# A change to a kernel

A Trainium2 kernel in raw Bass. Each change is traced through the code before it is run; then its result is given, and at the end why.

## The inputs

From the reference program:

~~~python
kernel_name = 'mk_sandwich_d2_jaxref_r8_be8f3e'
~~~

The reference program's inputs, by name, type and shape:

~~~text
L0_attn_x: float32 [4, 1024, 128]
L0_attn_Wqkv: float32 [384, 128]
L0_attn_Wout: float32 [128, 128]
L0_ffn_w_ln1: float32 [128]
L0_ffn_Wq: float32 [128, 1024]
L0_ffn_Wkva: float32 [128, 48]
L0_ffn_Wkvb: float32 [16, 512]
L0_ffn_Wo: float32 [1024, 128]
L0_ffn_w_ln2: float32 [128]
L0_ffn_Wgate: float32 [128, 8]
L0_ffn_expert_bias: float32 [8]
L0_ffn_Wg: float32 [8, 128, 64]
L0_ffn_Wu: float32 [8, 128, 64]
L0_ffn_Wd: float32 [8, 64, 128]
L0_ffn_sWg: float32 [1, 128, 64]
L0_ffn_sWu: float32 [1, 128, 64]
L0_ffn_sWd: float32 [1, 64, 128]
L1_attn_w_qkv: float32 [128, 384]
L1_ffn_U1: float32 [128, 32]
L1_ffn_V1: float32 [32, 512]
L1_ffn_b1: float32 [512]
L1_ffn_U2: float32 [512, 32]
L1_ffn_V2: float32 [32, 128]
L1_ffn_b2: float32 [128]
~~~

## The kernel

This version passes the check below. Parts that the changes do not touch are left out, as marked.

~~~python
from contextlib import ExitStack
import concourse.bass as bass
from concourse import mybir
import numpy as np
P = 128
F32 = mybir.dt.float32
BF16 = mybir.dt.bfloat16
ALU = mybir.AluOpType
ACT = mybir.ActivationFunctionType
AX_X = mybir.AxisListType.X
BATCH, T, C = 4, 1024, 128
TOK = BATCH * T
TILES = TOK // P
CH = 512
CT = CH // P
HALVES = T // CH
KB = T // P
HEADS, QUAD = 16, 4
NQ = HEADS // QUAD
ITEMS = BATCH * NQ
UNIT = CH
ROWS_P = (KB * (KB + 1) // 2) * P // UNIT
UNITS = ROWS_P * QUAD
VW = 32
EPS = 1e-5
BASE = 1
NEG = -1e30
QTERM = (0, 0, 0, 1, 1, 2)
KTERM = (0, 1, 2, 0, 1, 0)
LAT, ROPE, MD = 16, 32, 48
EXPERTS, TOPK, INNER = 8, 2, 64
PAIRS = EXPERTS // 2
# ... lines 33 to 35 left out
    units = []
    for g in range(ROWS_P):
        segs = []
        for off, (k, q) in enumerate(blocks[4 * g:4 * g + 4]):
# ... lines 40 to 43 left out
        units.append([tuple(s) for s in segs])
# ... lines 45 to 48 left out
    units = []
    for g in range(ROWS_P):
        segs = []
        for off, (q, k) in enumerate(blocks[4 * g:4 * g + 4]):
# ... lines 53 to 56 left out
        units.append([tuple(s) for s in segs])
    return units
S_UNITS = key_major_units()
M_UNITS = query_major_units()
def build(nc, ins, consts, out):
    stack = ExitStack()
    with stack:
# ... lines 64 to 66 left out
        def sem(name):
            phase_sems.append(nc.alloc_semaphore(name=name))
            nc.sync.sem_inc(phase_sems[-1], BASE)
            return phase_sems[-1]
# ... lines 71 to 76 left out
        def wait_alone(eng, semaphore, value, *others):
            pairs = [(x, v + BASE if isinstance(v, int) else eng.to_reg(v + BASE))
                     for x, v in ((semaphore, value), *others)]
            eng.wait_ge(semaphore, BASE + 1)
            for x, v in pairs:
                eng.wait_ge(x, v)
        q8_d = scratch("q8_d", [ITEMS, 2, 3, 8, 2, T], BF16)
        k8_d = scratch("k8_d", [ITEMS, 2, 3, 8, 2, T], BF16)
        v8_d = scratch("v8_d", [TOK, HEADS * VW])
        qm_d = scratch("qm_d", [ITEMS, 3, MD, QUAD, T], BF16)
        vm_d = scratch("vm_d", [TOK, VW])
        mx_d = scratch("mx_d", [ITEMS, 3, QUAD, T], BF16)
        o_d = scratch("o_d", [ITEMS, P, T])
# ... lines 90 to 94 left out
        zero_f = sb("zero_f", [P, P])
# ... lines 96 to 101 left out
        ps = stack.enter_context(nc.psum_tensor("ps", [P, 8, UNIT], F32))
        pmax = sb("pmax", [P, QUAD, KB, 2])
        mx_sb = sb("mx_sb", [P, 2, QUAD * KB])
        MR = QUAD * KB
        mx_turned = sb("mx_turned", [P, MR])
        m_parts = sb("m_parts", [P, 2, 3, MR], BF16)
        m_rest = sb("m_rest", [P, MR])
        o_sb = sb("o_sb", [P, 1, T])
        kterm_d = [scratch(f"kterm{c}_d", [BATCH, 2 * MD, T], BF16) for c in range(3)]
        NB = 4
        q_buf = sb("q_buf", [P, NB, 3 * QUAD * T], BF16)
        k_buf = sb("k_buf", [P, NB, 3 * T], BF16)
        v_buf = sb("v_buf", [P, NB, KB * QUAD * VW])
# ... lines 115 to 139 left out
            def _(sp):
                sp.dma_start(x_res[:, :, :], ins["x"].rearrange("b (t p) c -> p (b t) c", p=P)).then_inc(ld_w, 16)
                for n, w in w_sb.items():
                    sp.dma_start(w[tuple(slice(None) for _ in w.shape)], consts[n]).then_inc(ld_w, 16)
                sp.wait_ge(ld_w, 16 * (1 + len(w_sb)) + BASE)
# ... lines 145 to 172 left out
            def _(dve):
                dve.wait_ge(fold_mm, 1 + BASE)
                for half in range(2):
                    for qd in range(2):
                        nc.vector.tensor_copy(
                            wabs[:, half, qd, :, :],
                            ps[:, 0, (half * 8 + qd * 4) * LAT:(half * 8 + qd * 4 + 4) * LAT]
                            .rearrange("p (h r) -> p r h", h=QUAD))
                dve.wait_ge(fold_mm, 2 + BASE)
                nc.vector.tensor_copy(wout_m[:, 0, :], ps[:, 1, 0:C])
                nc.vector.tensor_copy(wout_m[:, 1, :], ps[:, 2, 0:C])
# ... lines 184 to 251 left out
        def run_chunks(eng, body, front=(), rest=None):
# ... lines 253 to 306 left out
                def _(pool):
                    with pool.Fori(0, BATCH) as b:
                        for u in range(2):
                            norm.inverse(pool, b, u)
                        for u in range(2):
                            for s in range(2):
                                pool.wait_ge(s_p2, 4 * b + 2 * u + s + 1 + BASE)
                                nc.gpsimd.tensor_tensor(parts[:, u, s, 2, :], rest[:, u, s, :], parts[:, u, s, 1, :],
                                                        ALU.subtract).then_inc(s_p3, 1)
# ... lines 316 to 368 left out
        def attention(name, scale, latent, has_max, clip):
            S_BANKS, M_BANKS = (4, 2) if has_max else (6, 0)
# ... lines 371 to 383 left out
            s_s = sem(nm + "_s")
            s_e = sem(nm + "_e")
            s_clip = sem(nm + "_clip")
            s_sel = sem(nm + "_sel")
            s_pv = sem(nm + "_pv")
            s_oc = sem(nm + "_oc")
            s_ost = sem(nm + "_ost")
            s_m = sem(nm + "_m")
            s_mr = sem(nm + "_mr")
            s_pm = sem(nm + "_pm")
            s_mT = sem(nm + "_mT")
            s_m1 = sem(nm + "_m1")
            s_m2 = sem(nm + "_m2")
            s_m3 = sem(nm + "_m3")
            s_m4 = sem(nm + "_m4")
            s_mst = sem(nm + "_mst")
            s_one = sem(nm + "_one")
            s_oneld = [sem(nm + f"_oneld{h}") for h in range(2)]
            s_pi = sem(nm + "_pi")
# ... lines 403 to 416 left out
            def slot(i, off=0):
                return (i + off) % NB
            def uses(b, i, off=0):
                return b + (i + off) // NB + 1
            def run_items(eng, item, first=None, rest=None):
                if first is not None:
                    first()
                item(0, 0, 0)
                with eng.Fori(0, BATCH - 1) as b:
                    for i in range(1, NQ + 1):
                        item(b, i, None)
                for i in range(1, NQ):
                    item(BATCH - 1, i, (BATCH - 1) * NQ + i)
                if rest is not None:
                    rest()
            def count_of(eng, b, i):
                if isinstance(b, int):
                    return b * NQ + i
                count = eng.alloc_register()
                eng.reg_mov(count, b * NQ + i)
                return eng.snap(count, donate=True, min_val=i, max_val=(BATCH - 2) * NQ + i)
            with nc.Block() as block:
                @block.sync
                def _(sp):
# ... lines 441 to 518 left out
                    def item(b, i, last):
                        n = b * NQ + i
                        if last is None or last + 2 < ITEMS:
                            sp.wait_ge(s_s, UNITS * n + BASE)
                            load(b, i, 2)
                        if last != 0:
                            store(n - 1)
                        if has_max and (last is None or last + 1 < ITEMS):
                            maxima(b, i, 1)
                    def store(n):
                        sp.wait_ge(s_oc, n + 1 + BASE)
                        sp.dma_start(o_d[bass.ds(n, 1), :, :].rearrange("n p t -> (n p) t"), o_sb[:, 0, :])\
                            .then_inc(s_ost, 16)
# ... lines 532 to 534 left out
                def _(pe):
                    def score_unit(n, i, t):
                        g, j = divmod(t, QUAD)
                        bank = s_bank0 + t % S_BANKS
                        s = slot(i)
                        pe.wait_ge(s_e, UNITS * n + t + 1 + BASE)
                        for k, q0, nq, off in S_UNITS[g]:
                            o = ps[:, bank, off * P:(off + nq) * P]
                            if latent:
                                for c in range(3):
                                    mm = nc.tensor.matmul(o, ks[0:97, s, c, k * P:(k + 1) * P],
                                                          qs[0:97, s, c, j, q0 * P:(q0 + nq) * P],
                                                          start=(c == 0), stop=(c == 2))
                            else:
                                mm = nc.tensor.matmul(o, qs[:, s, 1, j // 2, k * P:(k + 1) * P],
# ... lines 550 to 552 left out
                    def max_unit(m, b, i, off, k):
# ... lines 554 to 559 left out
                        bank = m_bank0 + k % M_BANKS
                        for q, k0, nk, o_, _ in M_UNITS[g]:
                            o = ps[:, bank, o_ * P:(o_ + nk) * P]
                            has_diag = k0 + nk - 1 == q
                            if latent:
                                mm = nc.tensor.matmul(o, qs[0:96, s, 0, j, q * P:(q + 1) * P],
                                                      ks[0:96, s, 0, k0 * P:(k0 + nk) * P],
                                                      start=True, stop=not has_diag, skip_group_check=True)
                            else:
                                mm = nc.tensor.matmul(o, qs[:, s, 0, j, q * P:(q + 1) * P],
                                                      qs[:, s, 1, j // 2, k0 * P:(k0 + nk) * P],
                                                      start=True, stop=not has_diag, skip_group_check=True)
                            if has_diag:
                                mm = nc.tensor.matmul(ps[:, bank, (o_ + nk - 1) * P:(o_ + nk) * P],
                                                      ident_bf[:, :], causal_bf[:, :], start=False, stop=True,
                                                      skip_group_check=True)
                        mm.then_inc(s_m, 1)
                    def value_row(n, i, g):
# ... lines 578 to 584 left out
                        for k, q0, nq, off in S_UNITS[g]:
                            for bank, lo, hi in ((0, 0, 4), (1, 4, 8)):
# ... lines 587 to 589 left out
                                for j in range(QUAD):
                                    v = vs[:, s, k, 0:VW] if latent else vs[:, s, k, j * VW:(j + 1) * VW]
                                    mm = nc.tensor.matmul(
# ... lines 593 to 595 left out
                                        skip_group_check=True)
                        mm.then_inc(s_pv, 1)
                    def first():
# ... lines 599 to 610 left out
                    def item(b, i, last):
# ... lines 612 to 627 left out
                def _(act):
                    def item(b, i, last):
                        n = b * NQ + i
                        for t in range(UNITS):
                            g, j = divmod(t, QUAD)
                            act.wait_ge(s_s, UNITS * n + t + 1 + BASE)
                            if j == 0:
                                act.wait_ge(s_pv, ROWS_P * n + g + 1 + BASE)
                            nc.scalar.activation(pr_buf[:, (g % PRING) * QUAD + j, :],
                                                 ps[:, s_bank0 + t % S_BANKS, :], ACT.Exp, scale=scale)\
                                .then_inc(s_e, 1)
                    run_items(act, item, lambda: act.sem_inc(s_e, S_BANKS))
                @block.gpsimd
                def _(pool):
                    def item(b, i, last):
                        n = b * NQ + i
                        for t in range(UNITS):
                            g, j = divmod(t, QUAD)
                            for k, q0, nq, off in diag[g]:
                                if clip:
                                    wait_alone(pool, s_clip, UNITS * n + t + 1)
                                else:
                                    wait_alone(pool, s_e, UNITS * n + t + 1 + S_BANKS)
                                blk = pr_buf[:, (g % PRING) * QUAD + j, off * P:(off + 1) * P]
                                nc.gpsimd.affine_select(out=blk, in_=blk, compare_op=ALU.is_ge, fill=0.0, base=0,
                                                        pattern=[[1, P]], channel_multiplier=-1).then_inc(s_sel, 1)
                    if has_max and not latent:
                        nc.gpsimd.memset(minus_one, -1.0).then_inc(s_one, 1)
# ... lines 656 to 659 left out
                def _(dve):
                    def reduce_unit(m, i, off, k):
                        j, g = divmod(k, ROWS_P)
                        n = m + off
                        dve.wait_ge(s_m, UNITS * n + k + 1 + BASE)
                        if k == 0:
                            dve.wait_ge(s_pm, n + BASE)
                        bank = m_bank0 + k % M_BANKS
# ... lines 668 to 670 left out
                        r.then_inc(s_mr, 1)
                        if k == UNITS - 1:
                            dve.wait_ge(s_mr, UNITS * (n + 1) + M_BANKS + BASE)
                            if not (isinstance(n, int) and n == 0):
                                dve.wait_ge(s_mT, n + BASE)
                            nc.vector.tensor_reduce(mx_sb[:, (i + off) % 2, :],
                                                    pmax[:, :, :, :].rearrange("p j q a -> p (j q) a"),
                                                    AX_X, ALU.max).then_inc(s_pm, 1)
                    def split_maxima(m, i, off):
                        n = m + off
                        mp = m_parts[:, (i + off) % 2, :, :]
                        dve.wait_ge(s_pm, n + 1 + BASE)
                        dve.wait_ge(s_m4, n + BASE)
                        nc.vector.transpose(mx_turned[:, :], mx_sb[:, (i + off) % 2, :]).then_inc(s_mT, 1)
                        dve.wait_ge(s_mT, n + 1 + BASE)
                        dve.wait_ge(s_mst, 16 * (P // MR) * n + BASE)
                        nc.vector.tensor_copy(mp[:, 0, :], mx_turned[:, :]).then_inc(s_m1, 1)
                        dve.wait_ge(s_m1, n + 1 + BASE)
                        nc.vector.tensor_tensor(m_rest[:, :], mx_turned[:, :], mp[:, 0, :], ALU.subtract)\
                            .then_inc(s_m2, 1)
                        dve.wait_ge(s_m2, n + 1 + BASE)
                        nc.vector.tensor_copy(mp[:, 1, :], m_rest[:, :]).then_inc(s_m3, 1)
                        dve.wait_ge(s_m3, n + 1 + BASE)
                        nc.vector.tensor_tensor(mp[:, 2, :], m_rest[:, :], mp[:, 1, :], ALU.subtract)\
                            .then_inc(s_m4, 1)
                    def first():
                        if not latent:
                            clear(dve, (0, 1), s_clear[0])
                        if has_max:
                            dve.sem_inc(s_mr, M_BANKS)
                            nc.vector.memset(pmax[:, :, :, :], -3.0e38).then_inc(s_pi, 1)
                            if latent:
                                nc.vector.memset(ks[96:97, :, :, :], -1.0).then_inc(s_one, 1)
                            dve.wait_ge(s_pi, 1 + BASE)
                            for k in range(UNITS):
                                reduce_unit(0, 0, 0, k)
                            split_maxima(0, 0, 0)
                            for k in range(LEAD):
                                reduce_unit(0, 0, 1, k)
                    def copy_outputs(n):
                        dve.wait_ge(s_pv, ROWS_P * (n + 1) + PRING + BASE)
                        dve.wait_ge(s_ost, 16 * n + BASE)
                        nc.vector.tensor_copy(o_sb[:, 0, :].rearrange("p (a t) -> p a t", a=2),
                                              ps[:, o_bank:o_bank + 2, :]).then_inc(s_oc, 1)
                    def item(b, i, last):
                        n = count_of(dve, b, i)
                        for t in range(UNITS):
                            g, j = divmod(t, QUAD)
                            if clip:
                                dve.wait_ge(s_e, UNITS * n + t + 1 + S_BANKS + BASE)
                                p = pr_buf[:, (g % PRING) * QUAD + j, :]
                                nc.vector.tensor_scalar(p, p, float(np.exp(-10.0)), float(np.exp(10.0)),
                                                        ALU.max, ALU.min).then_inc(s_clip, 1)
                            if has_max:
                                for off, k in m_events(t, last):
                                    reduce_unit(n, i, off, k)
                                if t == UNITS - LEAD + 1 and (last is None or last + 1 < ITEMS):
                                    split_maxima(n, i, 1)
# ... lines 729 to 734 stand in the diff
            oT = work(2, NQ, CH)
            rden = work(2, CT, HEADS)
            on = work(2, CT, C)
            onT = work(2, CH)
            y = work(2, CT, C)
            s_ld = [sem(f"{name}_ld{u}") for u in range(2)]
            s_T = sem(name + "_T")
            s_rd = sem(name + "_rd")
            s_on = sem(name + "_on")
            s_T2 = sem(name + "_T2")
            s_c2 = sem(name + "_c2")
            s_y = sem(name + "_y")
            s_yc = sem(name + "_yc")
            s_res = sem(name + "_res")
            banks = (0, 1, 6, 7)
            with nc.Block() as block:
                @block.sync
                def _(sp):
                    def load(b, u, ahead):
                        sp.wait_ge(s_T, 8 * b + 4 * u + 1 + BASE)
                        sp.dma_start(oT[:, u, :, :],
                                     o_d[bass.ds(b * NQ, NQ), :, u * CH:(u + 1) * CH]
                                     .rearrange("n p t -> p n t")).then_inc(s_ld[u], 16)
                    run_chunks(sp, load)
                @block.tensor
                def _(pe):
                    pe.sem_inc(s_T, CT + 1)
                    if wo is not None:
                        pe.sem_inc(s_T2, 2)
                    def turn_outputs(b, u):
                        pe.wait_ge(s_ld[u], 16 * (b + 1) + BASE)
# ... lines 766 to 787 left out
                def _(act):
                    def body(b, u, ahead):
                        act.wait_ge(s_T2, 2 * b + u + 3 + BASE)
                        act.wait_ge(s_y, 2 * b + BASE)
                        nc.scalar.activation(onT[:, u, :], ps[:, 2 + u, :], ACT.Copy).then_inc(s_c2, 1)
                        act.wait_ge(s_y, 2 * b + u + 1 + BASE)
                        act.wait_ge(s_res, 2 * b + u + 1 + BASE)
                        nc.scalar.activation(y[:, u, :, :].rearrange("p a b -> p (a b)"), ps[:, 4 + u, :],
                                             ACT.Copy).then_inc(s_yc, 1)
                    if wo is not None:
                        run_chunks(act, body)
                @block.gpsimd
                def _(pool):
                    run_chunks(pool, lambda b, u, ahead: norm.inverse(pool, b, u))
                @block.vector
                def _(dve):
                    dve.sem_inc(s_on, CT)
                    dve.sem_inc(s_res, 2)
# ... lines 806 to 836 left out
                    def add(b, u):
# ... lines 838 to 843 left out
        def project_latent():
# ... lines 845 to 850 left out
            JOBS = 7
# ... lines 852 to 854 left out
            rest = work(JOBS, CH)
# ... lines 856 to 880 left out
            def behind(u, j, d):
                at = u * JOBS + j - d
# ... lines 883 to 886 left out
            with nc.Block() as block:
                @block.vector
                def _(dve):
# ... lines 890 to 900 left out
                    def third_part(b, u, j):
                        n, r, rows, rot = job(b, u, j)
# ... lines 903 to 905 left out
                    def jobs(b, u, ahead):
# ... lines 907 to 911 left out
                        for j in range(JOBS):
                            n, r, rows, rot = job(b, u, j)
# ... lines 914 to 934 left out
                def _(pool):
# ... lines 936 to 938 left out
                    def first_rest(b, u, j):
                        n, r, rows, rot = job(b, u, j)
# ... lines 941 to 1083 left out
                def _(sp):
                    def load(b, u, ahead):
                        sp.wait_ge(s_T, 8 * b + 4 * u + 1 + BASE)
                        sp.dma_start(oT[:, u, :, :],
                                     o_d[bass.ds(b * NQ, NQ), :, u * CH:(u + 1) * CH]
                                     .rearrange("n p t -> p n t")).then_inc(s_ld[u], 16)
                        sp.wait_ge(s_x2, 2 * b + u + 1 + BASE)
                        sp.dma_start(xx[:, u, :, :],
                                     xx_d[bass.ds(b * T + u * CH, CH), :].rearrange("(t p) c -> p t c", p=P))\
                            .then_inc(s_xx[u], 16)
                    run_chunks(sp, load)
# ... lines 1095 to 1126 left out
                def _(act):
                    def body(b, u, ahead):
                        for half in range(2):
                            act.wait_ge(s_T2, 4 * b + 2 * u + half + 4 + BASE)
                            act.wait_ge(s_y, 2 * b + BASE)
                            nc.scalar.activation(onT[:, u, half, :], ps[:, 2 + 2 * u + half, :], ACT.Copy)\
                                .then_inc(s_c2, 1)
                    run_chunks(act, body)
# ... lines 1135 to 1158 left out
        def experts():
# ... lines 1160 to 1163 left out
            GP = PAIRS + 1
# ... lines 1165 to 1198 left out
            with nc.Block() as block:
# ... lines 1200 to 1240 left out
                def _(pool):
                    pool.sem_inc(rms.s_go, 1)
                    def front(b):
                        for u in range(2):
                            rms.inverse(pool, b, u)
                    def body(b, following):
                        if following is not None:
                            front(following)
                        for u in range(2):
                            norm.inverse(pool, b, u)
                    run_sequences(pool, body, front)
                @block.tensor
                def _(pe):
# ... lines 1254 to 1278 left out
                    def body(b, following):
# ... lines 1280 to 1296 left out
                        for u in range(2):
# ... lines 1298 to 1300 left out
                            for t in range(CT):
                                for j in range(GP):
                                    rows = P if j < PAIRS else INNER
# ... lines 1304 to 1311 left out
                def _(dve):
                    dve.sem_inc(s_h, 2)
                    def gate(b, u):
# ... lines 1315 to 1319 left out
                        pr = prob[:, u, :, :]
# ... lines 1321 to 1358 left out
                    def body(b, following):
                        for u in range(2):
                            dve.wait_ge(s_z, 2 * b + BASE)
                            for j in range(GP):
                                n = 2 * GP * b + GP * u + j
                                rows = P if j < PAIRS else INNER
# ... lines 1365 to 1389 left out
        def low_rank_ffn():
# ... lines 1391 to 1412 left out
            with nc.Block() as block:
                @block.vector
                def _(dve):
# ... lines 1416 to 1423 left out
                    def body(b, u, ahead):
# ... lines 1425 to 1436 left out
                        nc.vector.tensor_tensor(tiles_of(x_res, b, u), tiles_of(x_res, b, u), y[:, u, :, :],
                                                ALU.add).then_inc(s_res, 1)
                    run_chunks(dve, body, (front, lambda b, u: front(0, 1)))
                @block.gpsimd
                def _(pool):
                    def body(b, u, ahead):
                        if not isinstance(b, int):
                            norm.inverse(pool, b + 1, u)
                        norm2.inverse(pool, b, u)
                    run_chunks(pool, body, (lambda b, u: norm.inverse(pool, 0, 0),
                                            lambda b, u: norm.inverse(pool, 0, 1)))
                @block.tensor
                def _(pe):
                    pe.sem_inc(s_h, FB + 1)
                    pe.sem_inc(s_y, 2)
# ... lines 1452 to 1479 left out
                def _(act):
                    act.sem_inc(s_gl, FB)
                    def copy_turned(b, u):
                        act.wait_ge(s_T, 2 * b + u + 1 + BASE)
                        act.wait_ge(s_h, FB * (2 * b + u) + 1 + BASE)
                        nc.scalar.activation(xnT[:, u, :], ps[:, u, :], ACT.Copy).then_inc(s_xT, 1)
                    def body(b, u, ahead):
                        act.wait_ge(s_y, 2 * b + u + 1 + BASE)
                        for f in range(FB):
                            act.wait_ge(s_h, FB * (2 * b + u + 1) + f + 2 + BASE)
                            nc.scalar.activation(hT[:, u, f, :], ps[:, h_bank0 + f, :], ACT.Gelu_apprx_tanh,
                                                 bias=w_sb["b1"][:, f:f + 1]).then_inc(s_gl, 1)
                        if ahead is not None:
                            copy_turned(*ahead)
                    run_chunks(act, body, (copy_turned,))
                @block.sync
                def _(sp):
                    def body(b, u, ahead):
                        sp.wait_ge(s_res, 2 * b + u + 1 + BASE)
                        sp.dma_start(out.rearrange("b (t p) c -> p (b t) c", p=P)
                                     [:, bass.ds((b * HALVES + u) * CT, CT), :],
                                     tiles_of(x_res, b, u)).then_inc(s_st[u], 16)
                    run_chunks(sp, body)
                    for u in range(2):
                        sp.wait_ge(s_st[u], 16 * BATCH + BASE)
# ... lines 1505 to 1511 stand in the diff
        project_latent()
        end_phase()
        attention("am", 0.125, latent=True, has_max=True, clip=False)
        end_phase()
        finish_latent()
        end_phase()
        experts()
# ... lines 1519 to 1525 stand in the diff
        low_rank_ffn()
        end_phase()
def lay_out(inputs):
    a = {k: np.asarray(v) for k, v in inputs.items()}
    f = np.float32
    order = np.arange(C).reshape(NQ, 2, 2, 8).transpose(0, 2, 3, 1).reshape(-1)
    w0, w1 = a["L0_attn_Wqkv"].T, a["L1_attn_w_qkv"]
    c = {
        "wq0": w0[:, 0:C][:, order], "wk0": w0[:, C:2 * C][:, order], "wv0": w0[:, 2 * C:],
        "wq1": w1[:, 0:C][:, order], "wk1": w1[:, C:2 * C][:, order], "wv1": w1[:, 2 * C:],
        "wout0": a["L0_attn_Wout"].T,
    }
    wq = a["L0_ffn_Wq"].reshape(C, HEADS, 64)
    c["wq_nope"] = wq[:, :, 0:32].transpose(2, 1, 0)
    rope = wq[:, :, 32:].reshape(C, NQ, QUAD, 32).transpose(0, 1, 3, 2)
    swap = np.arange(32).reshape(16, 2)[:, ::-1].reshape(-1)
    c["wq_rope"] = rope.reshape(C, NQ, P)
    c["wq_rope_sw"] = rope[:, :, swap].reshape(C, NQ, P)
    c["wkva"] = a["L0_ffn_Wkva"]
    c["wkva_sw"] = np.concatenate([a["L0_ffn_Wkva"][:, 0:LAT], a["L0_ffn_Wkva"][:, LAT + swap]], axis=1)
    wkvb = a["L0_ffn_Wkvb"].reshape(LAT, HEADS, 32)
    z = np.zeros((32, HEADS, P), f)
    for h in range(HEADS):
        z[:, h, (h % 8) * LAT:(h % 8 + 1) * LAT] = wkvb[:, h].T
# ... lines 1550 to 1554 left out
    c["bias"] = np.broadcast_to(a["L0_ffn_expert_bias"], (P, EXPERTS))
# ... lines 1556 to 1586 left out
~~~

## The check

Each version is built for the chip and then run in the instruction-level simulator with its race detector on. The run must end, and the outputs must be finite and agree with the reference within bounds. A version can fail by a data race, a semaphore race, a deadlock, NaN or inf, wrong values, a read of memory that it has not written, or a refusal by the build. The simulator fills memory that was never written with NaN and refuses most reads of bytes that still belong to an earlier tile.

## Change 1, to the kernel above

~~~diff
--- before.py
+++ after.py
@@ -729,6 +729,355 @@
                             if t == QUAD - 1 and last != 0:
                                 copy_outputs(n - 1)
                     run_items(dve, item, first, lambda: copy_outputs(ITEMS - 1))
+        def attention8(name, scale, has_max, clip):
+            PAIRS_I = 2 * ROWS_P
+            NSB = 2 if has_max else 3
+            LEAD = 3
+            PLAG, PRING = 2, 4
+            assert NQ % PRING == 0
+            o_bank, s_bank0, m_bank0, M_BANKS = 0, 2, 6, 2
+            DIMS = 48
+            KROWS = DIMS + 3 if has_max else DIMS
+            n_loads = 2 * (6 + 3) + 1
+            qs = q_buf[:, :, 0:2 * T].rearrange("p n (a t) -> p n a t", a=2)
+            ks = q_buf[:, :, 2 * T:4 * T].rearrange("p n (a t) -> p n a t", a=2)
+            vs = v_buf[:, :, :].rearrange("p n (k w) -> p n k w", k=KB)
+            spare = k_buf[:, :, :].rearrange("p n t -> p (n t)").bitcast(F32)
+            o_two = spare[:, 0:2 * T].rearrange("p (a t) -> p a t", a=2)
+            mask_f = spare[:, 2 * T:2 * T + CH]
+            minus_one = spare[0:3, 2 * T + CH:2 * T + 3 * CH].bitcast(BF16)[:, 0:2 * T]
+            ring = q_buf[:, 0:2, 4 * T:12 * T].bitcast(F32).rearrange("p n (u t) -> p n u t", t=UNIT)
+            def units(i, g, j, cnt=1):
+                at = ((ROWS_P * i + g) % PRING) * QUAD + j
+                return ring[:, at // 8, at % 8:at % 8 + cnt, :]
+            nm = name
+            s_ld = [sem(f"{nm}_ld{s}") for s in range(NB)]
+            s_mrow = [sem(f"{nm}_mrow{s}") for s in range(NB)]
+            s_s = sem(nm + "_s")
+            s_e = sem(nm + "_e")
+            s_clip = sem(nm + "_clip")
+            s_sel = sem(nm + "_sel")
+            s_pv = sem(nm + "_pv")
+            s_oc = sem(nm + "_oc")
+            s_ost = [sem(nm + f"_ost{a}") for a in range(2)]
+            s_m = sem(nm + "_m")
+            s_mr = sem(nm + "_mr")
+            s_pm = sem(nm + "_pm")
+            s_mT = sem(nm + "_mT")
+            s_m1 = sem(nm + "_m1")
+            s_m2 = sem(nm + "_m2")
+            s_m3 = sem(nm + "_m3")
+            s_m4 = sem(nm + "_m4")
+            s_mst = sem(nm + "_mst")
+            s_one = sem(nm + "_one")
+            s_oneld = sem(nm + "_oneld")
+            s_pi = sem(nm + "_pi")
+            diag = [[s for s in unit if s[0] == s[1]] for unit in S_UNITS]
+            diags_before = [sum(2 * len(d) for d in diag[:g]) for g in range(ROWS_P + 1)]
+            DIAGS = diags_before[-1]
+            def slot(i, off=0):
+                return (i + off) % NB
+            def uses(b, i, off=0):
+                return b + (i + off) // NB + 1
+            def run_items(eng, item, first=None, rest=None):
+                if first is not None:
+                    first()
+                item(0, 0, 0)
+                with eng.Fori(0, BATCH - 1) as b:
+                    for i in range(1, NQ + 1):
+                        item(b, i, None)
+                for i in range(1, NQ):
+                    item(BATCH - 1, i, (BATCH - 1) * NQ + i)
+                if rest is not None:
+                    rest()
+            def count_of(eng, b, i):
+                if isinstance(b, int):
+                    return b * NQ + i
+                count = eng.alloc_register()
+                eng.reg_mov(count, b * NQ + i)
+                return eng.snap(count, donate=True, min_val=i, max_val=(BATCH - 2) * NQ + i)
+            def max_row(g, last):
+                off, r = divmod(g + LEAD, ROWS_P)
+                if last is not None and last + 1 + off >= ITEMS:
+                    return None
+                return 1 + off, r
+            with nc.Block() as block:
+                @block.sync
+                def _(sp):
+                    def load(b, i, off):
+                        s = slot(i, off)
+                        n = b * NQ + i + off
+                        seq = b + (i + off) // NQ
+                        quad = (i + off) % NQ
+                        for pr in range(2):
+                            for t in range(6):
+                                sp.dma_start(qs[64 * pr + 8 * t:64 * pr + 8 * t + 8, s, :, :],
+                                             q8_d[bass.ds(n, 1), pr, QTERM[t], :, :, :]
+                                             .rearrange("n d h t -> (n d) h t")).then_inc(s_ld[s], 16)
+                            for t0, cnt in ((0, 3), (3, 2), (5, 1)):
+                                sp.dma_start(
+                                    ks[64 * pr + 8 * t0:64 * pr + 8 * (t0 + cnt), s, :, :],
+                                    k8_d[bass.ds(n, 1), pr, 0:cnt, :, :, :]
+                                    .rearrange("n c d h t -> (n c d) h t")).then_inc(s_ld[s], 16)
+                        sp.dma_start(vs[:, s, :, :],
+                                     v8_d[bass.ds(seq * T, T), quad * QUAD * VW:(quad + 1) * QUAD * VW]
+                                     .rearrange("(k p) w -> p k w", p=P)).then_inc(s_ld[s], 16)
+                    def maxima(b, i, off):
+                        n = b * NQ + i + off
+                        s = slot(i, off)
+                        sp.wait_ge(s_m4, n + 1 + BASE)
+                        for a in range(P // MR):
+                            sp.dma_start(mx_d[bass.ds(n, 1), :, :, :]
+                                         .rearrange("n c h (k a q) -> a (n h k) c q", a=P // MR, q=MR)[a],
+                                         m_parts[MR * a:MR * (a + 1), (i + off) % 2, :, :]).then_inc(s_mst, 16)
+                        sp.wait_ge(s_mst, 16 * (P // MR) * (n + 1) + BASE)
+                        for pr in range(2):
+                            sp.dma_start(qs[64 * pr + DIMS:64 * pr + KROWS, s, :, :],
+                                         mx_d[bass.ds(n, 1), :, :, :]
+                                         .rearrange("n c (a r) t -> (n c) a r t", r=2)[:, :, pr, :])\
+                                .then_inc(s_mrow[s], 16)
+                    def first():
+                        load(0, 0, 0)
+                        load(0, 0, 1)
+                        if has_max:
+                            sp.wait_ge(s_one, 1 + BASE)
+                            for s in range(NB):
+                                for pr in range(2):
+                                    sp.dma_start(ks[64 * pr + DIMS:64 * pr + KROWS, s, :, :],
+                                                 minus_one.rearrange("p (a t) -> p a t", a=2))\
+                                        .then_inc(s_oneld, 16)
+                            maxima(0, 0, 0)
+                    def item(b, i, last):
+                        n = b * NQ + i
+                        if last is None or last + 2 < ITEMS:
+                            sp.wait_ge(s_s, PAIRS_I * n + BASE)
+                            load(b, i, 2)
+                        if last != 0:
+                            store(b, i - 1)
+                        if has_max and (last is None or last + 1 < ITEMS):
+                            maxima(b, i, 1)
+                    def store(b, i):
+                        n = b * NQ + i
+                        sp.wait_ge(s_oc, n + 1 + BASE)
+                        sp.dma_start(o_d[bass.ds(n, 1), :, :].rearrange("n p t -> (n p) t"), o_two[:, i % 2, :])\
+                            .then_inc(s_ost[i % 2], 16)
+                    run_items(sp, item, first, lambda: store(BATCH - 1, NQ - 1))
+                    for a in range(2):
+                        sp.wait_ge(s_ost[a], 16 * ITEMS // 2 + BASE)
+                @block.tensor
+                def _(pe):
+                    def score_pair(n, i, g, p):
+                        t = 2 * g + p
+                        bank = s_bank0 + 2 * (t % NSB)
+                        s = slot(i)
+                        wait_alone(pe, s_e, PAIRS_I * n + t + 1)
+                        for k, q0, nq, off in S_UNITS[g]:
+                            for pr in range(2):
+                                rows = slice(64 * pr, 64 * pr + KROWS)
+                                mm = nc.tensor.matmul(ps[:, bank + pr, off * P:(off + nq) * P],
+                                                      ks[rows, s, p, k * P:(k + 1) * P],
+                                                      qs[rows, s, p, q0 * P:(q0 + nq) * P],
+                                                      start=True, stop=True)
+                        mm.then_inc(s_s, 1)
+                    def max_unit(m, b, i, off, g, j):
+                        n = m + off
+                        s = slot(i, off)
+                        p, pr = divmod(j, 2)
+                        rows = slice(64 * pr, 64 * pr + DIMS)
+                        if g == 0 and j == 0:
+                            pe.wait_ge(s_ld[s], 16 * n_loads * uses(b, i, off) + BASE)
+                        wait_alone(pe, s_mr, UNITS * n + QUAD * g + j + 1)
+                        for q, k0, nk, o_, _ in M_UNITS[g]:
+                            mm = nc.tensor.matmul(ps[:, m_bank0 + j % M_BANKS, o_ * P:(o_ + nk) * P],
+                                                  qs[rows, s, p, q * P:(q + 1) * P],
+                                                  ks[rows, s, p, k0 * P:(k0 + nk) * P],
+                                                  start=True, stop=True)
+                        mm.then_inc(s_m, 1)
+                    def value_row(n, i, g, part=None):
+                        s = slot(i)
+                        if part != 1:
+                            if clip:
+                                pe.wait_ge(s_clip, PAIRS_I * n + 2 * (g + 1) + BASE)
+                            else:
+                                pe.wait_ge(s_e, PAIRS_I * n + 2 * (g + 1) + NSB + BASE)
+                            pe.wait_ge(s_sel, DIAGS * n + diags_before[g + 1] + BASE)
+                            if g == 0:
+                                pe.wait_ge(s_oc, n + BASE)
+                        for k, q0, nq, off in S_UNITS[g]:
+                            for bank, lo, hi in ((0, 0, 4), (1, 4, 8)):
+                                a, z = max(q0, lo), min(q0 + nq, hi)
+                                if a >= z:
+                                    continue
+                                for j in range(QUAD):
+                                    mm = nc.tensor.matmul(
+                                        ps[VW * j:VW * (j + 1), o_bank + bank, (a - lo) * P:(z - lo) * P],
+                                        vs[:, s, k, j * VW:(j + 1) * VW],
+                                        units(i, g, j)[:, 0, (off + a - q0) * P:(off + z - q0) * P],
+                                        start=(k == 0), stop=(k == hi - 1), tile_position=(0, VW * j),
+                                        skip_group_check=True)
+                        mm.then_inc(s_pv, 1)
+                    def max_units(n, b, i, off, g, which):
+                        for j in which:
+                            max_unit(n, b, i, off, g, j)
+                    def first():
+                        pe.sem_inc(s_pv, PRING)
+                        if has_max:
+                            for g in range(ROWS_P):
+                                max_units(0, 0, 0, 0, g, range(QUAD))
+                            for g in range(LEAD):
+                                max_units(0, 0, 0, 1, g, range(QUAD))
+                            pe.wait_ge(s_oneld, 16 * 2 * NB + BASE)
+                    def item(b, i, last):
+                        s = slot(i)
+                        n = count_of(pe, b, i)
+                        if has_max:
+                            pe.wait_ge(s_mrow[s], 16 * 2 * uses(b, i) + BASE)
+                        pe.wait_ge(s_ld[s], 16 * n_loads * uses(b, i) + BASE)
+                        for g in range(ROWS_P):
+                            ahead = max_row(g, last) if has_max else None
+                            score_pair(n, i, g, 0)
+                            if ahead is not None:
+                                max_units(n, b, i, *ahead, (0, 1))
+                            score_pair(n, i, g, 1)
+                            if g >= PLAG:
+                                value_row(n, i, g - PLAG)
+                            elif last != 0:
+                                value_row(n - 1, i - 1, g - PLAG + ROWS_P)
+                            if ahead is not None:
+                                max_units(n, b, i, *ahead, (2, 3))
+                    def rest():
+                        for g in range(ROWS_P - PLAG, ROWS_P):
+                            value_row(ITEMS - 1, ITEMS - 1, g)
+                    run_items(pe, item, first, rest)
+                @block.scalar
+                def _(act):
+                    def copy_outputs(b, i):
+                        n, half = b * NQ + i, i % 2
+                        act.wait_ge(s_pv, ROWS_P * (n + 1) + PRING + BASE)
+                        act.wait_ge(s_ost[half], 16 * (2 * b + i // 2) + BASE)
+                        nc.scalar.activation(o_two[:, half, :].rearrange("p (a t) -> p a t", a=2),
+                                             ps[:, o_bank:o_bank + 2, :], ACT.Copy).then_inc(s_oc, 1)
+                    def item(b, i, last):
+                        n = b * NQ + i
+                        for g in range(ROWS_P):
+                            for p in range(2):
+                                t = 2 * g + p
+                                bank = s_bank0 + 2 * (t % NSB)
+                                act.wait_ge(s_s, PAIRS_I * n + t + 1 + BASE)
+                                if p == 0:
+                                    act.wait_ge(s_pv, ROWS_P * n + g + 1 + BASE)
+                                nc.scalar.activation(units(i, g, 2 * p, 2), ps[:, bank:bank + 2, :],
+                                                     ACT.Exp, scale=scale).then_inc(s_e, 1)
+                                if has_max and g == PLAG and p == 0 and last != 0:
+                                    copy_outputs(b, i - 1)
+                    def first():
+                        act.sem_inc(s_e, NSB)
+                    run_items(act, item, first, (lambda: copy_outputs(BATCH - 1, NQ - 1)) if has_max else None)
+                @block.gpsimd
+                def _(pool):
+                    def split_maxima(n, half):
+                        mp = m_parts[:, half, :, :]
+                        wait_alone(pool, s_mT, n + 1, (s_mst, 16 * (P // MR) * n))
+                        nc.gpsimd.tensor_copy(mp[:, 0, :], mx_turned[:, :]).then_inc(s_m1, 1)
+                        wait_alone(pool, s_m1, n + 1)
+                        nc.gpsimd.tensor_tensor(m_rest[:, :], mx_turned[:, :], mp[:, 0, :], ALU.subtract)\
+                            .then_inc(s_m2, 1)
+                        wait_alone(pool, s_m2, n + 1)
+                        nc.gpsimd.tensor_copy(mp[:, 1, :], m_rest[:, :]).then_inc(s_m3, 1)
+                        wait_alone(pool, s_m3, n + 1)
+                        nc.gpsimd.tensor_tensor(mp[:, 2, :], m_rest[:, :], mp[:, 1, :], ALU.subtract)\
+                            .then_inc(s_m4, 1)
+                    def item(b, i, last):
+                        n = b * NQ + i
+                        for g in range(ROWS_P):
+                            for p in range(2):
+                                for k, q0, nq, off in diag[g]:
+                                    if clip:
+                                        wait_alone(pool, s_clip, PAIRS_I * n + 2 * g + p + 1)
+                                    else:
+                                        wait_alone(pool, s_e, PAIRS_I * n + 2 * g + p + 1 + NSB)
+                                    blk = units(i, g, 2 * p, 2)[:, :, off * P:(off + 1) * P]
+                                    nc.gpsimd.affine_select(out=blk, in_=blk, compare_op=ALU.is_ge, fill=0.0, base=0,
+                                                            pattern=[[0, 2], [1, P]], channel_multiplier=-1)\
+                                        .then_inc(s_sel, 1)
+                            if has_max and g == ROWS_P - LEAD and (last is None or last + 1 < ITEMS):
+                                split_maxima(n + 1, (i + 1) % 2)
+                    def first():
+                        if has_max:
+                            nc.gpsimd.memset(minus_one, -1.0).then_inc(s_one, 1)
+                            nc.gpsimd.memset(mask_f[:, 0:CH - P], 0.0).then_inc(s_one, 1)
+                            nc.gpsimd.tensor_copy(mask_f[:, CH - P:], zero_f[:, :]).then_inc(s_one, 1)
+                            split_maxima(0, 0)
+                    run_items(pool, item, first)
+                @block.vector
+                def _(dve):
+                    def reduce_unit(m, i, off, g, j):
+                        n = m + off
+                        if g == 0 and j == 0:
+                            wait_alone(dve, s_m, UNITS * n + 1, (s_pm, n))
+                        else:
+                            wait_alone(dve, s_m, UNITS * n + QUAD * g + j + 1)
+                        bank = m_bank0 + j % M_BANKS
+                        for q, k0, nk, o_, part in M_UNITS[g]:
+                            sc = ps[:, bank, o_ * P:(o_ + nk) * P]
+                            mx = pmax[:, j, q, part:part + 1]
+                            if k0 + nk - 1 == q:
+                                r = nc.vector.tensor_tensor_reduce(
+                                    out=sc, in0=sc, in1=mask_f[:, (4 - nk) * P:], scale=1.0,
+                                    scalar=-3.0e38, op0=ALU.add, op1=ALU.max, accum_out=mx)
+                            else:
+                                r = nc.vector.tensor_reduce(mx, sc, AX_X, ALU.max)
+                        r.then_inc(s_mr, 1)
+                    def gather_maxima(m, i, off):
+                        n = m + off
+                        dve.wait_ge(s_mr, UNITS * (n + 1) + M_BANKS + BASE)
+                        if not (isinstance(n, int) and n == 0):
+                            dve.wait_ge(s_mT, n + BASE)
+                        nc.vector.tensor_reduce(mx_sb[:, (i + off) % 2, :],
+                                                pmax[:, :, :, :].rearrange("p j q a -> p (j q) a"),
+                                                AX_X, ALU.max).then_inc(s_pm, 1)
+                        dve.wait_ge(s_pm, n + 1 + BASE)
+                        dve.wait_ge(s_m4, n + BASE)
+                        nc.vector.transpose(mx_turned[:, :], mx_sb[:, (i + off) % 2, :]).then_inc(s_mT, 1)
+                    def first():
+                        if has_max:
+                            dve.sem_inc(s_mr, M_BANKS)
+                            nc.vector.memset(pmax[:, :, :, :], -3.0e38).then_inc(s_pi, 1)
+                            dve.wait_ge(s_pi, 1 + BASE)
+                            dve.wait_ge(s_one, 3 + BASE)
+                            for g in range(ROWS_P):
+                                for j in range(QUAD):
+                                    reduce_unit(0, 0, 0, g, j)
+                            gather_maxima(0, 0, 0)
+                            for g in range(LEAD):
+                                for j in range(QUAD):
+                                    reduce_unit(0, 0, 1, g, j)
+                    def copy_outputs(b, i):
+                        n, half = b * NQ + i, i % 2
+                        dve.wait_ge(s_pv, ROWS_P * (n + 1) + PRING + BASE)
+                        dve.wait_ge(s_ost[half], 16 * (2 * b + i // 2) + BASE)
+                        nc.vector.tensor_copy(o_two[:, half, :].rearrange("p (a t) -> p a t", a=2),
+                                              ps[:, o_bank:o_bank + 2, :]).then_inc(s_oc, 1)
+                    def item(b, i, last):
+                        n = count_of(dve, b, i)
+                        for g in range(ROWS_P):
+                            ahead = max_row(g, last) if has_max else None
+                            if clip:
+                                for p in range(2):
+                                    two = units(i, g, 2 * p, 2)
+                                    dve.wait_ge(s_e, PAIRS_I * n + 2 * g + p + 1 + NSB + BASE)
+                                    nc.vector.tensor_scalar(two, two,
+                                                            float(np.exp(-10.0)), float(np.exp(10.0)),
+                                                            ALU.max, ALU.min).then_inc(s_clip, 1)
+                                    if g == PLAG and p == 0 and last != 0:
+                                        copy_outputs(b, i - 1)
+                            if ahead is not None:
+                                off, r = ahead
+                                for j in range(QUAD):
+                                    reduce_unit(n, i, off, r, j)
+                                if r == ROWS_P - 1:
+                                    gather_maxima(n, i, off)
+                    run_items(dve, item, first, (lambda: copy_outputs(BATCH - 1, NQ - 1)) if clip else None)
         def finish_heads8(name, wo):
             area_at[0] = 0
             norm = Norm(name + "ln")
@@ -1505,7 +1854,7 @@
         end_phase()
         project_heads8("p0", w_sb["wq0"][:, :], w_sb["wk0"][:, :], w_sb["wv0"][:, :])
         end_phase()
-        attention("a0", 8.0 ** -0.5, latent=False, has_max=False, clip=True)
+        attention8("a0", 8.0 ** -0.5, has_max=False, clip=True)
         end_phase()
         finish_heads8("f0", w_sb["wout0"][:, :])
         end_phase()
@@ -1519,7 +1868,7 @@
         end_phase()
         project_heads8("p1", w_sb["wq1"][:, :], w_sb["wk1"][:, :], w_sb["wv1"][:, :])
         end_phase()
-        attention("a1", 8.0 ** -0.5, latent=False, has_max=True, clip=False)
+        attention8("a1", 8.0 ** -0.5, has_max=True, clip=False)
         end_phase()
         finish_heads8("f1", None)
         end_phase()
~~~

### Trace

1. Hunks in order.
   - Hunk 1 adds `attention8`. It lays `qs`, `ks` and `ring` over `q_buf`, `vs` over `v_buf`, and `o_two`, `mask_f`, `minus_one` over `k_buf`. PSUM: output banks 0-1, scores from 2, maxima in 6-7. It has its own set of semaphores and five engine programs.
   - Hunk 2 moves phase a0 (clip, no maxima) to it.
   - Hunk 3 moves a1 (maxima, no clip) to it.

2. Space. Blocks are 8·9/2 = 36, so `ROWS_P` = 9, `UNITS` = 36, `PAIRS_I` = 18. A `q_buf` slot is 12288 bf16: `qs` takes 0:2048, `ks` 2048:4096, and the ring 4096:12288 of slots 0 and 1. That is 4096 fp32, or 8 units per slot, 16 in all = `PRING`·`QUAD`. `at` for a pair starts at an even number, so `at % 8 + 2` never passes 8. `spare` is 6144 fp32: `o_two` 0:2048, `mask_f` 2048:2560, `minus_one` 2560:3584 (2048 bf16). All are disjoint, and no buffer is added.

3. Ring index and unrolled loops. Do the rows agree across items? `(9*i+g) % 4` at i=4 gives 36%4 = 0, as at i=0. In `rest`, i=15 gives 135%4 = 3, as i=3 does (27%4). `slot(15)` = 3. They agree.

4. Loads. `n_loads` is 2·9+1 = 19: six q copies and three k copies per `pr`, and one v. Rows 8·6 = 48 = `DIMS`. `QTERM` pairs with k groups 0,1,2 / 0,1 / 0, which is `KTERM`. Is the head right? `wq0` is permuted by `reshape(NQ,2,2,8).transpose(0,2,3,1)`, so the head within a quad is 2·a+r with r outermost. The load puts r in `pr` and a in the free dim, `divmod(j,2)` reads it so, and maxima use `"(a r) t"`. Exp writes units 2p, 2p+1 from banks `bank`, `bank+1`; `value_row` uses v column j. Consistent.

5. Does `load(b, i, 2)` overwrite a slot in use? At n it replaces item n-2, after `s_s` ≥ 18n+BASE. The last value rows of n-2 are issued in PE item n-1 at g=0,1, before the last score of n-1. The Trainium skill's TensorE page says matmuls complete in program order, so that `s_s` covers them. Maxima rows of n+1 replace n-3, already covered. Max units read rows 0:48 only, while these DMAs write 48:51.

6. Score banks. `s_e` holds BASE+NSB+exps; the wait is 18n+t+1+BASE, so exps ≥ 18n+t+1-NSB, the previous user of that bank pair. 18 divides by 3 and by 2, so `t % NSB` continues across items. With NSB=3 banks are 2-7 and no max unit runs; with NSB=2 they are 2-5, apart from 6-7.

7. Row tiles. Matmuls at partitions 0 and 64 can run together; the PSUM page warns that different row tiles must not share a bank at once. In `score_pair` pr 0 writes `bank`, pr 1 `bank + 1`. In `max_unit` `pr = j % 2` and the bank is 6 + j%2. Value rows use all rows and only banks 0-1. No bank is shared between row tiles.

8. Output accumulation. `start=(k == 0)` falls in rows 0 and 1, once for each of banks 0 and 1, per quadrant j. Later k accumulate. `g == 0` waits `s_oc` ≥ n+BASE, the evacuation of n-1.

9. Ring reuse. `s_pv` starts at PRING = 4. Exp of row R needs rows done ≥ R+1-4, so row R-4 is consumed. Could PE block? `value_row` R-2 follows scores R; exp R-2 needs value R-6. No cycle. Diagonals: two selects per diagonal, matching `sum(2 * len(d))`; DIAGS = 16. Clip, then select, then PE: pool waits `s_clip` and PE waits both.

10. Copying out. In a0, DVE copies n-1 at g=2, p=0, after clip of pair 4. PE issues rows 7, 8 of n-1 at g=0,1 before `value_row(n, 0)` at g=2, so they finish without the copy. Exp pair 4 needs rows done ≥ 9n-1, met. In a1 ACT does the same after its exp. `s_ost[half]` is required at 16·(2b+i//2): n=0 gives 0, n=2 gives 16, n=15 gives 16·7. One semaphore per half, final wait 16·8, so no two in-flight stores share one.

11. Maxima counts. `s_mr` = BASE+2+reductions; PE waits for k+1, so k-2 has been reduced in bank k%2. `max_row`: g=0..5 gives offset 1, rows 3..8; g=6..8 gives offset 2, rows 0..2; `first` supplies item 0 whole and rows 0-2 of item 1. The last items: last=14, g=6 gives 16 ≥ 16, None; last=15 is None throughout. PE and DVE both call the same function.

12. Deadlock around the split? DVE gathers n+1 at g=5, r=8. PE reaches that after value row 3. Pool waits for `s_mT` only after the selects of row 6, so selects up to 3 are available. SP waits `s_m4` after `load` of n+2, and PE needs that load at g=6; it was issued at SP item n's head. `store(n-1)` needs the early copy. No cycle closes. `first`: loads 0 and 1 precede the wait on `s_one`; pool increments it before `split_maxima(0, 0)`.

13. Split buffers. The DVE transpose waits `s_m4` ≥ n, so `mx_turned` is free. Pool waits all 64·n of `s_mst` before rewriting `m_parts`; each pool step waits on its predecessor. The DMA pair through `mx_d` is split by a full `s_mst` wait, as the DMA page demands. `s_mrow`: two DMAs per use, wait 32·uses.

14. First writes. `ks` rows 48:51 of four slots come from `minus_one`; PE waits 128 on `s_oneld` for 8 DMAs. DVE waits `s_one` 3, covering both halves of `mask_f`. SP waits 1: could another increment satisfy it? The minus_one memset is first of three on the same pool queue, which the PSUM page calls strict FIFO.

15. Is the mask right? `mask_f`'s last block is `zero_f`, filled in lines left out. If it were plain zeros, the maximum would only include future keys of the diagonal block; the shift cancels in softmax unless it is huge. If it holds the causal fill, it is exact. `mask_f[:, (4-nk)*P:]` has nk·128 columns, its last block on the diagonal.

16. Legality. `tensor_tensor_reduce` takes one PSUM input and one SBUF input and writes fp32 to PSUM, within the VectorE rules. The builder's handling of its arguments is not shown. Pool touches only SBUF: `ring`, `mx_turned`, `m_parts`, `m_rest`, `mask_f`, `minus_one`, `zero_f`. `pattern=[[0, 2], [1, P]]` matches [P, 2, P]. `wait_alone` first asks BASE+1, and every call has n+1 or more as its target, so it never asks more than the real wait.

17. Nothing found fails. The riskiest new access is ACT's exp into a ring row that PE may still read, closed by `act.wait_ge(s_pv, ROWS_P * n + g + 1 + BASE)` with PRING preloaded. What remains is the contents of `zero_f` and the builder's view of the masked reduce. The forecast is a pass.

Verdict before the run: it passes the check (chance of passing: 77 in 100).

### Result

The version passed the check. It also gave the right result on a Trainium2 chip.

## Why change 1 passed

A near version failed with a semaphore race:

~~~text
SemaphoreRace: DVE (I-4179) waits for semaphore $114 a0_ost >= 33, which can be met by SP (I-755) (incremented it to 33) and also by SP (I-819) (incremented it to 49): on hardware the wait may pass after either.
~~~

From that version to this one (the hunks that bear on the fault; 2 others are left out):

~~~diff
--- before.py
+++ after.py
@@ -761,5 +760,5 @@
             s_pv = sem(nm + "_pv")
             s_oc = sem(nm + "_oc")
-            s_ost = sem(nm + "_ost")
+            s_ost = [sem(nm + f"_ost{a}") for a in range(2)]
             s_m = sem(nm + "_m")
             s_mr = sem(nm + "_mr")
@@ -839,5 +838,4 @@
                                 .then_inc(s_mrow[s], 16)
                     def first():
-                        sp.sem_inc(s_ost, 16)
                         load(0, 0, 0)
                         load(0, 0, 1)
@@ -856,13 +854,15 @@
                             load(b, i, 2)
                         if last != 0:
-                            store(n - 1, (i + 1) % 2)
+                            store(b, i - 1)
                         if has_max and (last is None or last + 1 < ITEMS):
                             maxima(b, i, 1)
-                    def store(n, half):
+                    def store(b, i):
+                        n = b * NQ + i
                         sp.wait_ge(s_oc, n + 1 + BASE)
-                        sp.dma_start(o_d[bass.ds(n, 1), :, :].rearrange("n p t -> (n p) t"), o_two[:, half, :])\
-                            .then_inc(s_ost, 16)
-                    run_items(sp, item, first, lambda: store(ITEMS - 1, 1))
-                    sp.wait_ge(s_ost, 16 * (ITEMS + 1) + BASE)
+                        sp.dma_start(o_d[bass.ds(n, 1), :, :].rearrange("n p t -> (n p) t"), o_two[:, i % 2, :])\
+                            .then_inc(s_ost[i % 2], 16)
+                    run_items(sp, item, first, lambda: store(BATCH - 1, NQ - 1))
+                    for a in range(2):
+                        sp.wait_ge(s_ost[a], 16 * ITEMS // 2 + BASE)
                 @block.tensor
                 def _(pe):
@@ -952,7 +952,8 @@
                 @block.scalar
                 def _(act):
-                    def copy_outputs(n, half):
+                    def copy_outputs(b, i):
+                        n, half = b * NQ + i, i % 2
                         act.wait_ge(s_pv, ROWS_P * (n + 1) + PRING + BASE)
-                        act.wait_ge(s_ost, 16 * n + BASE)
+                        act.wait_ge(s_ost[half], 16 * (2 * b + i // 2) + BASE)
                         nc.scalar.activation(o_two[:, half, :].rearrange("p (a t) -> p a t", a=2),
                                              ps[:, o_bank:o_bank + 2, :], ACT.Copy).then_inc(s_oc, 1)
@@ -969,8 +970,8 @@
                                                      ACT.Exp, scale=scale).then_inc(s_e, 1)
                                 if has_max and g == PLAG and p == 0 and last != 0:
-                                    copy_outputs(n - 1, (i + 1) % 2)
+                                    copy_outputs(b, i - 1)
                     def first():
                         act.sem_inc(s_e, NSB)
-                    run_items(act, item, first, (lambda: copy_outputs(ITEMS - 1, 1)) if has_max else None)
+                    run_items(act, item, first, (lambda: copy_outputs(BATCH - 1, NQ - 1)) if has_max else None)
                 @block.gpsimd
                 def _(pool):
@@ -1052,7 +1053,8 @@
                                 for j in range(QUAD):
                                     reduce_unit(0, 0, 1, g, j)
-                    def copy_outputs(n, half):
+                    def copy_outputs(b, i):
+                        n, half = b * NQ + i, i % 2
                         dve.wait_ge(s_pv, ROWS_P * (n + 1) + PRING + BASE)
-                        dve.wait_ge(s_ost, 16 * n + BASE)
+                        dve.wait_ge(s_ost[half], 16 * (2 * b + i // 2) + BASE)
                         nc.vector.tensor_copy(o_two[:, half, :].rearrange("p (a t) -> p a t", a=2),
                                               ps[:, o_bank:o_bank + 2, :]).then_inc(s_oc, 1)
@@ -1069,5 +1071,5 @@
                                                             ALU.max, ALU.min).then_inc(s_clip, 1)
                                     if g == PLAG and p == 0 and last != 0:
-                                        copy_outputs(n - 1, (i + 1) % 2)
+                                        copy_outputs(b, i - 1)
                             if ahead is not None:
                                 off, r = ahead
@@ -1076,5 +1078,5 @@
                                 if r == ROWS_P - 1:
                                     gather_maxima(n, i, off)
-                    run_items(dve, item, first, (lambda: copy_outputs(ITEMS - 1, 1)) if clip else None)
+                    run_items(dve, item, first, (lambda: copy_outputs(BATCH - 1, NQ - 1)) if clip else None)
         def finish_heads8(name, wo):
             area_at[0] = 0
~~~

The easiest place to break is the reuse of the two halves of `o_two`. Stores of neighbouring items can be in flight together, and the copy of item n may only overwrite its half once the store of n-2 has landed.

The near version had one `s_ost` for both halves. It held BASE 1 plus 16 at the start, so store 0 raised it to 33 and store 1 to 49. DVE, before copying item 2, waited `16 * n + BASE`, that is 33. The message names exactly these: `a0_ost >= 33`, met by SP at 33 or at 49. The Trainium skill's DMA page states the rule: engine completions of a later DMA can fill the count, so each in-flight slot needs its own semaphore.

Here the wait is `dve.wait_ge(s_ost[half], 16 * (2 * b + i // 2) + BASE)`. For item 2 it asks `s_ost[0]` for 17, which only store 0 can supply. Store 2 cannot start before `sp.wait_ge(s_oc, n + 1 + BASE)` with n = 2, which needs that very copy. One store per semaphore is therefore outstanding. ACT holds the same wait for a1; the near message names only DVE in a0.

The trace in hindsight. The forecast was right. Step 10 decided it: it recounts the thresholds 0, 16 and 16·7 and closes with one semaphore per half, though it leaves out that store n+2 waits on the copy through `s_oc`. Step 17 names the exp ring as riskiest, while the near run points to `s_ost`, already closed in step 10. Step 14 leans on queue order for the `s_one` wait of 1. Step 15 rested on left-out lines for `zero_f`, and step 16 on the builder's unseen handling of the masked reduce; the pass and the right chip result settle that both serve for the tested inputs.

To carry over. When an output buffer is split in two halves so that two stores can be in flight, check that each half has its own DMA semaphore, and that the increments of the next store to that half are ordered after the wait on the previous one, or after the previous one's own increments.
